# Gated linear attention with decay network and Strassen-Winograd gated MLP

A Trainium2 kernel in Tile, and a series of changes to it. Each change is traced through the code, then its result is given.

The kernel processes 4096 tokens as 32 chunks of 128. A first phase computes gates, keys, queries and their splits per block of two chunks and parks them in DRAM; `gla_chunk` then runs the chunked attention, and the last phase runs the gated MLP in four groups of eight chunks with Winograd's block products. Each step is a closure appended to `sch` with a time, and `run(sch)` turns the list into instructions, so the times give the code order. Tensor-engine products accumulate in PSUM, the scalar and vector engines make high and low parts, the sync queue carries most DMAs, and Tile derives the waits from tile accesses and buffer releases. At `turn` the pool `b2` and two PSUM pools are closed, and `d2` and `rsT` take over the space; a flag chooses an exact path when a decay is too steep.

## The kernel

This version passes the check below. Parts that the changes do not touch are left out, as marked.

~~~python
import math
from contextlib import ExitStack
import numpy as np
import concourse.bass as bass
import concourse.tile as tile
from concourse import mybir
from concourse.bass import ds
from concourse._compat import with_exitstack
F32 = mybir.dt.float32
F32R = mybir.dt.float32r
BF16 = mybir.dt.bfloat16
I32 = mybir.dt.int32
AF = mybir.ActivationFunctionType
ALU = mybir.AluOpType
AX = mybir.AxisListType
PSUM = bass.MemoryType.PSUM
DRAM = bass.MemoryType.DRAM
P = 128
NB = 8
L = 512
D = 512
NCH = NB * L // P
NBLK = NCH // 2
KC = D // P
DQ = 256
NH = 16
HD = 32
NR = 16
NE = 8
FF = 1408
NF = FF // P
EPS = 1e-5
KSCALE = float(HD) ** -0.5
KSLOT = ((0, 0, 3), (1, 0, 2), (2, 0, 1))
QSLOT = ((0, 1, 3), (0, 1, 2), (0, 1, 1))
DECAY_MIN = math.exp(-30.0)
# ... lines 37 to 43 left out
):
# ... lines 45 to 54 left out
    dram = ctx.enter_context(tc.tile_pool(name="dram", bufs=1, space=DRAM))
    xn_d = [dram.tile([P, D], F32, name=f"xn_d{i}") for i in range(NCH)]
    f_all = dram.tile([NB, L, D], F32, name="f_all")
    f_d = [f_all[i // 4, (i % 4) * P : (i % 4 + 1) * P, :] for i in range(NCH)]
    x2_d = [dram.tile([P, D], F32, name=f"x2_d{i}") for i in range(NCH)]
    kt_d = [dram.tile([2, P, DQ], F32, name=f"kt_d{i}") for i in range(NBLK)]
    qc_d = [dram.tile([2, P, 2, P], F32, name=f"qc_d{i}") for i in range(NBLK)]
    sp_d = [dram.tile([2, 3, 2, P, 2, P], BF16, name=f"sp_d{i}") for i in range(NBLK)]
    x_f = x.rearrange("b l d -> (b l) d")
    out_f = out.rearrange("b l d -> (b l) d")
    const = ctx.enter_context(tc.tile_pool(name="const", bufs=1))
    ca = const.tile([P, P + KC + KC * NR], F32, name="ca")
    ident, ln1 = ca[:, :P], ca[:, P : P + KC]
    g1raw = ca[:, P + KC :].rearrange("p (k r) -> p k r", r=NR)
    cb = const.tile([P, P + DQ + KC], F32, name="cb")
    mask, ln2 = cb[:, :P], cb[:, P + DQ :]
    bd = cb[:, P : P + DQ].rearrange("p (h e) -> p h e", e=HD)
    ln1k = const.tile([P, KC], F32, name="ln1k")
    neghalf = const.tile([P, NH], F32, name="neghalf")
    pool.memset(neghalf, -0.5)
    r2_all = const.tile([P, NCH], F32, name="r2_all")
    r2sq_all = const.tile([P, NCH], F32, name="r2sq_all")
    e_all = const.tile([P, NCH, 2], F32, name="e_all")
    ee_all = const.tile([P, NCH - 1, 2], F32, name="ee_all")
    flag = const.tile([1, 1], F32, name="flag")
    flag_i = const.tile([1, 1], I32, name="flag_i")
# ... lines 81 to 86 left out
    w2p = w2ctx.enter_context(tc.tile_pool(name="w2p", bufs=1, side="right", reuse_waits="tile"))
    w2t = {}
    for nm in ("v", "g", "o"):
        w2t[nm] = [w2p.tile([P, KC, D], F32R, tag=f"w{nm}{j}", name=f"w{nm}{j}") for j in ("h", "l")]
    w2src = {"v": (Wv, ln1), "g": (Wg, ln1), "o": (Wo, None)}
    def load_w2(sch, t, step, pl):
# ... lines 93 to 97 left out
        def dma():
            r["raw"] = pl.tile([P, D], F32, tag="raw", name="raw", bufs=4)
            sync.dma_start(out=r["raw"], in_=src[k * P : (k + 1) * P, :])
        def scale():
            if sc is not None:
                dve.tensor_scalar(r["raw"], r["raw"], sc[:, k : k + 1], None, ALU.mult)
        def mean():
            if nm == "v":
                r["mu"] = pl.tile([P, NH], F32, tag="wmu", name="wmu")
# ... lines 107 to 112 left out
        def split():
            dve.tensor_tensor(lo, r["raw"], hi.bitcast(F32), ALU.subtract)
# ... lines 115 to 118 left out
    w1p = p1.enter_context(tc.tile_pool(name="w1p", bufs=1))
    a2 = p1.enter_context(tc.tile_pool(name="a2", bufs=2))
    psT = p1.enter_context(tc.tile_pool(name="psT", bufs=2, space=PSUM))
    psM = p1.enter_context(tc.tile_pool(name="psM", bufs=4, space=PSUM))
    psS = p1.enter_context(tc.tile_pool(name="psS", bufs=2, space=PSUM))
    T1 = 25.45
    def bank(pl, name):
        return pl.tile([P, 512], F32, tag="b", name=name)
    Uw = [w1p.tile([P, KC, D], F32R, name=f"u{j}") for j in "hl"]
    F1w = [w1p.tile([P, KC, D], F32R, name=f"f1{j}") for j in "hl"]
    QKw = [w1p.tile([P, KC, D], F32R, name=f"qk{j}") for j in "hl"]
    Vw = [w1p.tile([P, KC, D], F32R, name=f"vt{j}") for j in "hl"]
    g1st = w1p.tile([P, KC, 3, 2, NR], F32R, name="g1st")
    f2st = w1p.tile([P, KC, 2, NE], F32R, name="f2st")
    g2st = w1p.tile([96, DQ], F32R, name="g2st")
    cc = w1p.tile([P, P + DQ + 2 + KC + NE + KC * NE], F32, name="cc")
# ... lines 135 to 137 left out
    ones2 = w1p.tile([2, 96], F32R, name="ones2")
    def weight_ops(sch):
        raws = {}
        def dma(src, w, k, tag):
            def go():
                if tag == "rr":
                    if k % 2 == 0:
                        raws["rr"] = a2.tile([P, 2, 512], F32, tag=tag, name="raw", bufs=1)
                    r = raws["rr"][:, k % 2]
                else:
                    r = a2.tile([P, 512], F32, tag=tag, name="raw", bufs=4 if tag == "raw" else 2)
                raws[id(w), k] = r
                sync.dma_start(out=r, in_=src[k * P : (k + 1) * P, :])
            return go
        def hi(w, k):
            return lambda: act.copy(w[0][:, k], raws[id(w), k])
        def lo(w, k):
            return lambda: dve.tensor_tensor(w[1][:, k], raws[id(w), k], w[0][:, k].bitcast(F32), ALU.subtract)
# ... lines 156 to 159 left out
            def go():
                for q, sc in ((0, ln1), (1, ln1k)):
                    c = slice(q * DQ, (q + 1) * DQ)
                    act.mul(w[0][:, k, c], raws[id(w), k][:, c], sc[:, k : k + 1])
            return go
        def qk_lo(w, k):
            def go():
                for q, sc in ((0, ln1), (1, ln1k)):
                    c = slice(q * DQ, (q + 1) * DQ)
                    dve.scalar_tensor_tensor(w[1][:, k, c], raws[id(w), k][:, c], sc[:, k : k + 1],
                                             w[0][:, k, c].bitcast(F32), ALU.mult, ALU.subtract)
# ... lines 171 to 185 left out
        def g1l():
            dve.tensor_tensor(g1st[:, :, :, 1, :], b3(g1raw), g1st[:, :, :, 0, :].bitcast(F32), ALU.subtract)
# ... lines 188 to 200 left out
    def ffn_block(sch, b, B):
# ... lines 202 to 204 left out
        def at(o, fn, o_end=None, o_beg=None, o_b1=None):
            if end and o_end is not None:
                o = o_end
            if b == 0 and o_beg is not None:
                o = o_beg
            if b == 1 and o_b1 is not None:
                o = o_b1 - T1
            sch.append((base + o, fn))
        r2b = r2_all[:, 2 * b : 2 * b + 2]
        def x_load():
            c["x"] = []
            for j in range(2):
                i = 2 * b + j
                xt = a2.tile([P, D], F32, tag=f"xt{j}", name=f"xt{j}")
                sync.dma_start(out=xt, in_=x_f[i * P : (i + 1) * P, :])
                c["x"].append(xt)
        def x_stats(js):
            if js[0] == 0:
                c["mv"] = a2.tile([P, 2, 2], F32, name="mv")
                c["ve"] = a2.tile([P, 2], F32, name="ve")
                c["rs"] = a2.tile([P, 2], F32, name="rs")
            for j in js:
                st = a2.tile([P, 6], F32, tag="st", name="st")
# ... lines 228 to 243 left out
        def x_r2():
            pool.tensor_tensor(r2b, c["ve"], neghalf[:, :2], ALU.pow)
        def r2_hi():
            c["r2s"] = a2.tile([P, 2, 2], F32R, name="r2s")
# ... lines 248 to 255 left out
        def r2_row():
            c["r2r"] = a2.tile([2, 2 * P], F32R, name="r2r", bufs=1)
            act.copy(c["r2r"], c["pr2"][:2, : 2 * P])
        def r2_bc():
            mm(c["pr2"][:96, 2 * P :], ones2, c["r2r"], start=True, stop=True)
# ... lines 261 to 281 left out
        at(-T1 + 22.7, r2_bc, None, 2.25, T1 + 0.91)
        def trans(key, src, j):
            def go():
                pt = c[key, j] = bank(psT, "p" + key)
                s = c[src][j]
                for k in range(KC):
                    nc.tensor.transpose(pt[:, k * P : (k + 1) * P], s[:, k * P : (k + 1) * P], ident)
            return go
        def x_hi(j):
            def go():
                if j == 0:
                    c["xh"] = a2.tile([P, KC, 2 * P], F32R, name="xh")
                    c["xl"] = a2.tile([P, KC, 2 * P], F32R, name="xl")
                act.copy(c["xh"][:, :, j * P : (j + 1) * P], c["xT", j].rearrange("p (k t) -> p k t", k=KC))
            return go
        def x_lo(j):
            def go():
                s = slice(j * P, (j + 1) * P)
                dve.tensor_tensor(c["xl"][:, :, s], c["xT", j].rearrange("p (k t) -> p k t", k=KC),
                                  c["xh"][:, :, s].bitcast(F32), ALU.subtract)
# ... lines 302 to 312 left out
        def z1s():
            c["zf"] = a2.tile([96, 2 * P], F32, name="zf", bufs=1)
            dve.tensor_copy(c["zf"], c["pr2"][:96, 2 * P :])
            dve.tensor_tensor(c["zf"], c["pz1"][:96, : 2 * P], c["zf"], ALU.mult)
        def z1h():
            c["zs"] = a2.tile([96, 2 * P], F32R, name="zs", bufs=1)
            act.copy(c["zs"], c["zf"])
        def z1l():
            dve.tensor_tensor(c["zs"][32:64], c["zf"][32:64], c["zs"][32:64].bitcast(F32), ALU.subtract)
# ... lines 322 to 325 left out
        for e in range(KC):
            def h_mm(e=e):
                if e == 0:
                    c["hh"] = a2.tile([P, KC, 2 * P], F32R, name="hh", bufs=1)
                    c["hl"] = a2.tile([P, KC, 2 * P], F32R, name="hl", bufs=1)
# ... lines 331 to 336 left out
            def h_relu(e=e):
                c["hr", e] = a2.tile([P, 2 * P], F32, tag="hr", name="hr")
                act.activation(c["hr", e], c["ph", e], AF.Relu, bias=b1c[:, e : e + 1], scale=1.0)
            def h_hi(e=e):
                act.copy(c["hh"][:, e], c["hr", e])
            def h_lo(e=e):
                dve.tensor_tensor(c["hl"][:, e], c["hr", e], c["hh"][:, e].bitcast(F32), ALU.subtract)
# ... lines 344 to 352 left out
        def z_min():
            c["z"] = a2.tile([P, 2, 2, P], F32, name="z", bufs=1)
# ... lines 355 to 357 left out
        def z_abs():
            c["zt"] = a2.tile([P, 4, P], F32, tag="zt", name="zt", bufs=1)
# ... lines 360 to 362 left out
        def z_exp():
            act.activation(c["zt"], c["zt"], AF.Exp, scale=-1.0)
# ... lines 365 to 367 left out
        def z_tot():
            z = c["z"]
            t = a2.tile([P, 4], F32, name="ztot", bufs=1)
            dve.tensor_reduce(t, z, AX.X, ALU.add)
            dve.scalar_tensor_tensor(z[:, :, 0], t, -0.5, z[:, :, 0], ALU.mult, ALU.add)
        def z_cum():
            c["cu"] = a2.tile([P, 4, P], F32, tag="zt", name="cu", bufs=1)
# ... lines 375 to 390 left out
        def lg_copy():
            c["lg"] = a2.tile([16, 2 * P], F32, name="lg", bufs=1)
# ... lines 393 to 397 left out
        def lg_get():
            c["l2"] = a2.tile([P, 2, 2, NE], F32, name="l2", bufs=1)
            dve.tensor_copy(c["l2"], c["plt"][:, :32].rearrange("p (j a e) -> p j a e", j=2, a=2))
        def lg_max():
            l2 = c["l2"]
            al = c["al"] = a2.tile([P, 2, NE], F32, name="al")
            dve.tensor_tensor(al, l2[:, :, 0, :], l2[:, :, 1, :], ALU.add)
            dve.tensor_tensor(al, al, b2c[:, None, :].to_broadcast([P, 2, NE]), ALU.add)
            m = c["m"] = a2.tile([P, 2], F32, name="smx")
# ... lines 407 to 427 left out
        def e_exp():
            for nm, sc in (("ep", 1.0 / 16.0), ("em", -1.0 / 16.0)):
                c[nm] = a2.tile([P, 2, 2, P], F32, name=nm, bufs=1)
                act.activation(c[nm].rearrange("p y j t -> p (y j) t"), c["cu"], AF.Exp, scale=sc)
        def e_get():
            dve.tensor_copy(e_all[:, 2 * b : 2 * b + 2, :], c["ep"][:, :, :, P - 1].rearrange("p y j -> p j y"))
        def qk_gate(a):
            if a == 0:
                c["qk"] = a2.tile([P, 2, 2, 2, P], F32, name="qk", bufs=1)
# ... lines 437 to 439 left out
        def sp_0():
            c["sp"] = a2.tile([P, 2, 3, 512], BF16, name="sp", bufs=1)
            act.copy(c["sp"][:, :, 0], qkv())
        def sp_1():
            c["rr"] = a2.tile([P, 2, 512], F32, tag="rr", name="rr", bufs=1)
            dve.tensor_tensor(c["rr"], qkv(), c["sp"][:, :, 0], ALU.subtract)
            dve.tensor_copy(c["sp"][:, :, 1], c["rr"])
        def sp_2():
            pool.tensor_tensor(c["sp"][:, :, 2], c["rr"], c["sp"][:, :, 1], ALU.subtract)
        q = pool if end else sync
        def qc_store():
            q.dma_start(out=qc_d[b].rearrange("j p y t -> p j (y t)"), in_=c["qk"][:, :, 0].rearrange("p j y t -> p j (y t)"))
# ... lines 452 to 460 left out
        def kt_copy():
            c["kt"] = a2.tile([P, 2, DQ], F32, name="kts", bufs=1)
            act.copy(c["kt"], c["pkt"].rearrange("p (j c) -> p j c", j=2))
        def kt_store():
            q.dma_start(out=kt_d[b].rearrange("j p c -> p j c"), in_=c["kt"])
# ... lines 466 to 479 left out
        for j in range(2):
# ... lines 481 to 485 left out
            def vx_a(j=j):
                va = a2.tile([P, D], F32, tag="va", name="va")
# ... lines 488 to 491 left out
            def v_hi(j=j):
                c["vh", j] = a2.tile([P, KC, P], F32R, tag="vh", name="vh")
                act.copy(c["vh", j], c["vT", j].rearrange("p (k t) -> p k t", k=KC))
            def v_lo(j=j):
                c["vl", j] = a2.tile([P, KC, P], F32R, tag="vl", name="vl")
# ... lines 497 to 502 left out
            def f_out(j=j):
                if end and j == 0:
                    c["fe"] = a2.tile([P, 2, D], F32, tag="qk", name="fe", bufs=1)
                fs = c["fs", j] = c["fe"][:, j] if end else a2.tile([P, D], F32, tag="fs", name="fs")
                act.copy(fs, c["pf", j])
            def f_store(j=j):
                (pool if b >= NBLK - 2 else sync).dma_start(out=f_d[2 * b + j], in_=c["fs", j])
# ... lines 510 to 524 left out
    def steepness():
        emin = a2.tile([P, 1], F32, name="emin")
        dve.tensor_reduce(emin, e_all, AX.XY, ALU.min)
        pt = bank(psS, "pmin")
        nc.tensor.transpose(pt[:1, :P], emin, ident)
        dve.tensor_reduce(flag, pt[:1, :P], AX.X, ALU.min)
        dve.tensor_scalar(flag, flag, DECAY_MIN, None, ALU.is_lt)
        dve.tensor_tensor(ee_all, e_all[:, : NCH - 1], e_all[:, 1:], ALU.mult)
    sch.append(((NBLK - 1) * T1 + 27.0, steepness))
    def warm_up():
        z = a2.tile([P, 2 * P], F32, tag="hr", name="warm")
# ... lines 536 to 544 left out
    p3a = p3x.enter_context(tc.tile_pool(name="p3a", bufs=1, reuse_waits="tile"))
    p2 = ExitStack()
    a2 = p2.enter_context(tc.tile_pool(name="b2", bufs=1, reuse_waits="tile"))
    psK = p3x.enter_context(tc.tile_pool(name="qsK", bufs=1, space=PSUM, reuse_waits="tile"))
    psM = p3x.enter_context(tc.tile_pool(name="qsM", bufs=2, space=PSUM, reuse_waits="tile"))
    psC = p3x.enter_context(tc.tile_pool(name="qsC", bufs=1, space=PSUM, reuse_waits="tile"))
    psT = p2.enter_context(tc.tile_pool(name="qsT", bufs=1, space=PSUM, reuse_waits="tile"))
    psO = p2.enter_context(tc.tile_pool(name="qsO", bufs=1, space=PSUM, reuse_waits="tile"))
# ... lines 553 to 555 left out
    X = NCH * T2
    def gla_chunk(sch, i, C):
# ... lines 558 to 564 left out
        def at(o, fn, o_end=None, o_pre=None):
            if i == NCH - 1 and o_end is not None:
                o = o_end
            if i == NCH - 2 and o_pre is not None:
                o = o_pre
            sch.append((base + o, fn))
        def load_x():
            if i == NCH - 1:
                c["xn"] = p3a.tile([P, D], F32, tag="mx", name="xn", bufs=2)
            else:
                c["xn"] = a2.tile([P, D], F32, tag="xn", name="xn", bufs=4)
            sync.dma_start(out=c["xn"], in_=xn_d[i])
        def load_s():
            c["ks"] = a2.tile([96, NE, 2, P], BF16, tag="ks", name="ks", bufs=2)
            c["qs"] = a2.tile([96, NE, 2, P], BF16, tag="qs", name="qs", bufs=2)
            v = sp_d[i // 2][i % 2].rearrange("s a (c h) y t -> s a c (h y t)", c=NR)
            for dst, a, slots in ((c["ks"], 1, KSLOT), (c["qs"], 0, QSLOT)):
                n = 0
                for s0, step, cnt in slots:
                    src = v[s0 : s0 + cnt, a] if step else v[s0 : s0 + 1, a].to_broadcast([cnt, NR, 2 * NE * P])
                    sync.dma_start(out=dst[n * NR : (n + cnt) * NR].rearrange("p h y t -> p (h y t)"), in_=src)
                    n += cnt
        def load_k():
            if not last:
                c["kt"] = a2.tile([P, DQ], F32, tag="kt", name="kt", bufs=2)
                sync.dma_start(out=c["kt"], in_=kt_d[i // 2][i % 2])
            if not first:
                c["qc"] = a2.tile([P, 2, P], F32, tag="qc", name="qc", bufs=2)
# ... lines 593 to 596 left out
        def trans(src):
            def go():
                c["pt"] = psT.tile([P, 512], F32, tag="b", name="pt")
                for k in range(KC):
                    nc.tensor.transpose(c["pt"][:, k * P : (k + 1) * P], c[src][:, k * P : (k + 1) * P], ident)
            return go
        def thi(key, bufs):
            def go():
                c[key + "h"] = a2.tile([P, KC, P], F32R, tag=key + "h", name=key + "h", bufs=bufs)
                act.copy(c[key + "h"], c["pt"].rearrange("p (k t) -> p k t", k=KC))
            return go
        def tlo(key, bufs):
            def go():
                c[key + "l"] = a2.tile([P, KC, P], F32R, tag=key + "l", name=key + "l", bufs=bufs)
                dve.tensor_tensor(c[key + "l"], c["pt"].rearrange("p (k t) -> p k t", k=KC),
                                  c[key + "h"].bitcast(F32), ALU.subtract)
            return go
        def proj(key, x, w):
            def go():
                ps = c[key] = psM.tile([P, 512], F32, tag="b", name=key)
                for k in range(KC):
                    mm3(ps, c[x + "h"][:, k], c[x + "l"][:, k], w[0][:, k], w[1][:, k], k == 0, k == KC - 1)
            return go
        at((6.3, 2.65, 4.85, 6.52, 6.55, 9.1)[min(i, 5)] - T2, trans("xn"))
        at((6.9, 3.22, 4.9, 6.53, 8.1, 9.6)[min(i, 5)] - T2, thi("x", 2))
        at((7.5, 3.23, 5.95, 6.9, 8.56, 10.6)[min(i, 5)] - T2, tlo("x", 2))
        at(0.0, proj("pv", "x", w2t["v"]))
        def v_a():
            c["v"] = a2.tile([P, D], F32, tag="v", name="v")
            act.activation(c["v"], c["pv"], AF.Copy, scale=r2sq)
        def v_b():
            c["vs"] = a2.tile([P, 3, D], BF16, tag="vs", name="vs", bufs=2)
            act.activation(c["vs"][:, 0], c["pv"], AF.Copy, scale=r2sq)
        def v_c():
            c["rv"] = a2.tile([P, D], F32, tag="rv", name="rv")
            dve.tensor_tensor(c["rv"], c["v"], c["vs"][:, 0], ALU.subtract)
        at((2.635, 4.5, 6.07, 2.65)[min(i, 3)], v_a)
        at((2.636, 4.55, 6.08, 3.2)[min(i, 3)], v_b)
        at((2.9, 4.7, 6.15, 4.7)[min(i, 3)], v_c)
        at((3.5, 5.7, 6.25, 5.7)[min(i, 3)], lambda: act.copy(c["vs"][:, 1], c["rv"]))
        at((4.0, 10.0, 8.1, 8.1, 10.15)[min(i, 4)], lambda: pool.tensor_tensor(c["vs"][:, 2], c["rv"], c["vs"][:, 1], ALU.subtract), 10.0)
        for y in range(2):
            def sc(y=y):
                ps = c["psc", y] = psC.tile([P, NE, P], F32, tag="b", name="psc")
                for h in range(NE):
                    mm(ps[:, h], c["ks"][:, h, y], c["qs"][:, h, y], start=True, stop=True)
            def am(y=y):
                c["am", y] = a2.tile([P, NE, P], F32, tag="am", name="am", bufs=2)
                dve.tensor_tensor(c["am", y], c["psc", y], maskb, ALU.mult)
            def a0(y=y):
                c["at", y] = a2.tile([P, 3, NE, P], BF16, tag="at", name="at", bufs=3)
                act.copy(c["at", y][:, 0], c["am", y])
            def rr(y=y):
                (pool if i > 1 or (i, y) == (1, 0) else dve).tensor_tensor(c["am", y], c["am", y], c["at", y][:, 0], ALU.subtract)
            def a1(y=y):
                act.copy(c["at", y][:, 1], c["am", y])
# ... lines 653 to 661 left out
        def g_a():
            c["gt"] = a2.tile([P, D], F32, tag="gt", name="gt", bufs=2)
# ... lines 664 to 666 left out
        if not last:
            def kvm():
                c["pk"] = psK.tile([P, 2, DQ], F32, tag="b", name="pk")
                for y in range(2):
                    mm(c["pk"][:, y], c["kt"][:, y * P : (y + 1) * P], c["v"][:, y * DQ : (y + 1) * DQ], start=True, stop=True)
            def kve():
                c["kv"] = a2.tile([P, 2, DQ], F32, tag="kv", name="kv")
# ... lines 674 to 677 left out
            def kvn():
                c["Sn"] = a2.tile([P, 2, DQ], F32, tag="S", name="S", bufs=2)
                for y in range(2):
                    act.activation(c["Sn"][:, y], c["kv"][:, y], AF.Copy, scale=ee_all[:, i, y : y + 1])
            at(9.55, kvm)
            at(T2 + 0.9, kve)
            at(T2 + 1.5, kvs)
            at(T2 + (2.1, 6.06, 5.6, 2.1)[min(i, 3)], kvn)
        def inter():
            if not first:
# ... lines 688 to 690 left out
        def av(y):
            def go():
                if y == 0:
                    c["po"] = psO.tile([P, 2, NE, 2, HD], F32, tag="b", name="po")
                a, vs = c["at", y], c["vs"]
                for hh in range(NE):
                    h = y * NE + hh
                    cs = slice(h * HD, (h + 1) * HD)
                    o = c["po"][:, y, hh]
                    mm(o, a[:, 0, hh], vs[:, 0:2, cs], start=(hh == 0), stop=False, skip_group_check=True)
                    mm(o, a[:, 1, hh], vs[:, 0:2, cs], start=False, stop=False, skip_group_check=True)
                    mm(o[:, 0], a[:, 2, hh], vs[:, 0, cs], start=False, stop=False, skip_group_check=True)
                for hh in range(NE):
                    cs = slice((y * NE + hh) * HD, (y * NE + hh + 1) * HD)
                    mm(c["po"][:, y, hh, 0], a[:, 0, hh], vs[:, 2, cs], start=False, stop=first and hh == NE - 1,
                       skip_group_check=True)
# ... lines 707 to 710 left out
        def n_o1():
            c["o1"] = a2.tile([P, 2, NE, HD], F32, tag="o1", name="o1")
            act.activation(c["o1"], c["po"][:, :, :, 1], AF.Copy, scale=r2)
        def n_oc():
            c["oc"] = a2.tile([P, D], F32, tag="oc", name="oc")
            dve.scalar_tensor_tensor(c["oc"].rearrange("p (y h e) -> p y h e", y=2, h=NE), c["po"][:, :, :, 0], r2, c["o1"],
                                     ALU.mult, ALU.add)
        def n_sq():
            c["sq"] = a2.tile([P, D], F32, tag="o1", name="sq")
            act.activation(c["sq"], c["oc"], AF.Square)
        def n_yg():
            c["yg"] = a2.tile([P, D], F32, tag="yg", name="yg")
            dve.tensor_tensor(c["yg"], c["oc"], c["gt"], ALU.mult)
        def n_vr():
            c["vr"] = a2.tile([P, NH], F32, tag="vr", name="vr", bufs=2)
            dve.tensor_reduce(c["vr"], v3(c["sq"]), AX.X, ALU.add)
            dve.tensor_scalar(c["vr"], c["vr"], 1.0 / HD, EPS, ALU.mult, ALU.add)
        def n_rs():
            c["rs"] = a2.tile([P, NH], F32, tag="rs", name="rs", bufs=2)
# ... lines 730 to 736 left out
        at(T2 + (7.7 if i else 10.905), n_yg, T2 + 5.05)
# ... lines 738 to 740 left out
        at(2 * T2 + (6.0, 5.7, 5.7, 2.6)[min(i, 3)], trans("y"), T2 + 11.8, 2 * T2 + 4.7)
        at(2 * T2 + (6.05, 6.0, 6.0, 3.8)[min(i, 3)], thi("y", 1), T2 + 12.3, 2 * T2 + 4.75)
        at(2 * T2 + (6.1, 6.3, 6.3, 5.3)[min(i, 3)], tlo("y", 1), T2 + 12.8, 2 * T2 + 5.0)
        at(2 * T2 + 10.4, proj("pw", "y", w2t["o"]), T2 + 14.8, 2 * T2 + 6.6)
        def x2():
            if i == NCH - 1:
                c["x2"] = c["xn"]
            elif i == NCH - 2:
                c["x2"] = p3a.tile([P, D], F32, tag="mx", name="x2", bufs=2)
            else:
                c["x2"] = a2.tile([P, D], F32, tag="x2", name="x2")
            dve.tensor_tensor(c["x2"], c["pw"], c["xn"], ALU.add)
        def x2_store():
            sync.dma_start(out=x2_d[i], in_=c["x2"])
        at(2 * T2 + 13.05, x2, T2 + 15.1, 2 * T2 + 12.9)
        if i >= NCH - 2:
            sch.append((X + (15.5 if i == NCH - 1 else 13.0), x2_store))
        else:
            at(2 * T2 + 14.5, x2_store)
    bgc = a2.tile([P, D], F32, name="bgc")
    sch, C = [(-2.0 * T2, lambda: sync.dma_start(out=bgc, in_=bg.partition_broadcast(P)))], {}
    for i in range(NCH):
        gla_chunk(sch, i, C)
    NSB = 4
    TA, TW = 9.1, 5.22
    TB = NF * (TA + TW)
    base3 = X + 17.5
    d2p = {}
    SLOT = {"A11": 2, "A12": 3, "A22": 0, "S1": 5, "S2": 4, "S3": 6, "S4": 7}
    HOME = {"A11": "wvh", "S2": "wvl", "A12": "wgh", "S3": "wgl", "A22": "woh", "S4": "wol"}
    ORDER = ("A11", "S2", "A12", "S3", "S1", "A22", "S4")
    BM = {"B22": 0, "B11": 1, "B21": 2, "T1": 3, "T2": 4, "T3": 5, "T4": 6}
    rows128 = lambda d, i: d[i * P : (i + 1) * P, :]
    S, Bm = [{} for _ in range(NSB)], {}
    def x_prep(sch, s, times, dS):
        c = S[s]
        c["R"] = {}
        def x_load(t):
            def go():
                c["mx", t] = p3a.tile([P, D], F32, tag="mx", name="mx", bufs=2)
                sync.dma_start(out=c["mx", t], in_=x2_d[8 * s + t])
            return go
        def x_sq(t):
            def go():
                c["ms", t] = p3a.tile([P, 1], F32, tag="ms", name="ms", bufs=2)
                if t % 4 not in c["R"]:
                    c["R"][t % 4] = p3a.tile([P, 8, 2, P], F32, tag="R", name="R", bufs=4)
                sq = c["R"][t % 4][:, 4:6].rearrange("p a b t -> p (a b t)")
                act.activation(sq, c["mx", t], AF.Square, accum_out=c["ms", t])
            return go
        def x_ms(t):
            return lambda: dve.tensor_scalar(c["ms", t], c["ms", t], 1.0 / D, EPS, ALU.mult, ALU.add)
        def x_r(t):
            return lambda: pool.tensor_tensor(c["ms", t], c["ms", t], neghalf[:, :1], ALU.pow)
        def x_n(t):
            return lambda: dve.tensor_scalar(c["mx", t], c["mx", t], c["ms", t], None, ALU.mult)
        def x_T(t):
            def go():
                pt = c["mpt", t] = (d2p["T"].tile([P, 512], F32, tag="T", name="mpt") if s else psT.tile([P, 512], F32, tag="b", name="mpt"))
                for k in range(KC):
                    nc.tensor.transpose(pt[:, k * P : (k + 1) * P], c["mx", t][:, k * P : (k + 1) * P], ident)
            return go
        def x_R(t):
            def go():
                r = c["R"][t % 4][:, 2:4] if t < 4 else c["R"][t % 4][:, 0:2]
                r = r.rearrange("p a b t -> p (a b) t")
                for k in range(KC):
                    act.activation(r[:, k if t < 4 else k ^ 2], c["mpt", t][:, k * P : (k + 1) * P], AF.Copy, scale=ln2[:, k : k + 1])
            return go
        def x_S(p, n):
            def go():
                r = c["R"][p]
                o, a, b, op = ((5, 1, 0, ALU.add), (6, 2, 1, ALU.subtract), (4, 5, 2, ALU.subtract), (7, 3, 4, ALU.subtract))[n]
                dve.tensor_tensor(r[:, o], r[:, a], r[:, b], op)
            return go
        for n, t in enumerate((0, 4, 1, 5, 2, 6, 3, 7)):
            for u, fn in zip(times(n), (x_load(t), x_sq(t), x_ms(t), x_r(t), x_n(t), x_T(t), x_R(t))):
                sch.append((u, fn))
            if t > 3:
                for i, d in enumerate(dS):
                    sch.append((u + d, x_S(t - 4, i)))
    def a_conv(sch, s, m, p, th, tl, eng):
        c = S[s]
        r = lambda: c["R"][p][:, SLOT[m]]
        cs = slice(p * P, (p + 1) * P)
        def hi():
            if m not in c:
                pl, tag = (w2p, HOME[m]) if m in HOME else (p3a, "S1")
                c[m] = pl.tile([P, 2, 2, 512], F32R, tag=tag, name=m)
            act.copy(c[m][:, 0, :, cs], r())
        def lo():
            eng.tensor_tensor(c[m][:, 1, :, cs], r(), c[m][:, 0, :, cs].bitcast(F32), ALU.subtract)
        sch.append((th, hi))
        sch.append((tl, lo))
    def b_ops(sch, g, times):
        f = g % NF
        c = Bm[g] = {}
        def dma():
            if g > 1:
                c["raw"] = d2p["br"].pop() if d2p["br"] else d2p["d2"].tile([P, 1024], F32, tag="br", name="br", bufs=2)
                c["raw"] = c["raw"].rearrange("p (a m) -> p a m", a=4)
            elif g == 1:
                c["t"], c["raw"] = (S[0]["R"][p][:, 1:5].rearrange("p a b t -> p a (b t)") for p in (2, 3))
            else:
                c["all"] = p3a.tile([P, 8, 2 * P], F32, tag="R", name="br0", bufs=4)
                c["raw"], c["t"] = c["all"][:, :4], c["all"][:, 4:]
            sync.dma_start(out=c["raw"].rearrange("p a m -> p (a m)"), in_=W123[f, :, :1024])
        def adds():
            if g > 1:
                c["t"] = d2p["d2"].tile([P, 4, 2 * P], F32, tag="bt", name="bt")
            w, t = c["raw"], c["t"]
            dve.tensor_tensor(t[:, 0], w[:, 0], w[:, 2], ALU.subtract)
            dve.tensor_tensor(t[:, 2], w[:, 1], w[:, 0], ALU.subtract)
            dve.tensor_tensor(t[:, 1], w[:, 1], t[:, 0], ALU.subtract)
            dve.tensor_tensor(t[:, 3], w[:, 3], t[:, 1], ALU.subtract)
        def part(n):
            return (c["raw"][:, 1:], slice(0, 3)) if n == 0 else (c["t"], slice(3, 7))
        def hi(n):
            def go():
                if n == 0:
                    pl = d2p["d2"] if g % 2 else p3a
                    for j in "hl":
                        c[j] = pl.tile([P, 7, 2 * P], F32R, tag=f"b{j}{g % 2}", name=f"b{j}")
                src, s = part(n)
                act.copy(c["h"][:, s], src)
            return go
        def lo(n):
            def go():
                src, s = part(n)
                pool.tensor_tensor(c["l"][:, s], src, c["h"][:, s].bitcast(F32), ALU.subtract)
            return go
        for u, fn in zip(times, (dma, adds, hi(0), hi(1), lo(0), lo(1))):
            sch.append((u, fn))
    def ab_ops(sch, s, f, t0):
# ... lines 875 to 877 left out
        def prod(dst, a, m, start):
            def go():
                if a == "A11":
                    e["X"] = psK.tile([P, 512], F32, tag="b", name="X")
                if a == "S2":
                    e["Y"] = psM.tile([P, 512], F32, tag="b", name="Y")
                if a == "S1":
                    e["Z"] = d2p["T"].tile([P, 512], F32, tag="Z", name="Z") if g else psC.tile([P, 2, 512], F32, tag="b", name="Z")[:, 0]
                o, i = e[dst], BM[m]
                for k in range(2):
                    bh, bl = (b[j][:, i, k * P : (k + 1) * P] for j in "hl")
                    ah, al = c[a][:, 0, k], c[a][:, 1, k]
                    mm(o, bh, ah, start=start and k == 0, stop=False, skip_group_check=True)
                    mm(o, bh, al, start=False, stop=False, skip_group_check=True)
                    mm(o, bl, ah, start=False, stop=k == 1, skip_group_check=True)
            return go
        def tmp(n):
            if g:
                e[n] = d2p["d2"].tile([P, 512], F32, tag=n, name=n)
# ... lines 897 to 900 left out
        def u(h):
            return c["u"][:, f, h]
        def p1c():
            act.copy(tmp("P1"), e["X"])
        def u2():
            dve.tensor_tensor(tmp("U2"), e["P1"], e["Y"], ALU.add)
        def sa1():
            if f == 0:
                c["u"] = d2p["d2"].tile([P, NF, 2, 512], F32, tag="u", name="u")
            act.activation(u(0), e["X"], AF.Silu)
        def u3():
            dve.tensor_tensor(tmp("U3"), e["P1"], e["Y"], ALU.add)
        def c22():
            dve.tensor_tensor(e["U3"], e["U3"], e["Z"], ALU.add)
        def c21():
            dve.tensor_tensor(e["P1"], e["P1"], e["Y"], ALU.add)
        def sa2():
            act.activation(u(1), e["P1"], AF.Silu)
        def c12():
            dve.tensor_tensor(e["U2"], e["U2"], e["Z"], ALU.add)
        def gate(h):
            return lambda: dve.tensor_tensor(u(h), u(h), e["U3" if h else "U2"], ALU.mult)
        ops = (prod("X", "A11", "B11", True), prod("Y", "S2", "T2", True), prod("X", "A12", "B21", False),
               prod("Y", "S3", "T3", False), prod("Z", "S1", "T1", True), prod("Y", "A22", "T4", False),
               prod("Z", "S4", "B22", False), p1c, u2, sa1, u3, c22, c21, sa2, c12, gate(1), gate(0))
        times = (0.0, 1.3, 2.6, 3.9, 5.2, 6.5, 7.8, 1.35, 2.65, 3.95, 5.25, 6.55, 7.85, 8.6, 9.15, 9.2, 9.25)
        if g == 0:
            o = X - t0
            times = [o + x for x in (3.1, 8.0, 5.5, 12.5, 9.0, 15.3, 15.4, 3.75, 8.1, 14.92, 12.95, 12.96, 15.41, 15.5, 15.51, 15.6, 15.7)]
        elif g == 1:
            o = X - t0
            times = [o + x for x in (15.0, 15.7, 15.6, 15.9, 15.8, 16.0, 16.1, 15.1, 15.71, 15.65, 15.91, 15.95, 16.01, 16.05, 16.15, 16.2, 16.3)]
        for o, fn in zip(times, ops):
            sch.append((t0 + o, fn))
    def wo_ops(sch, s, f, t0):
        c = S[s]
        e = {}
        def w_dma():
            e["w"] = d2p["w2r"].pop() if d2p["w2r"] else d2p["d2"].tile([P, 512], F32, tag="w2r", name="w2r")
            sync.dma_start(out=e["w"], in_=W123[f, :, 1024:])
        def w_hi():
            e["wh"] = d2p["d2"].tile([P, 512], F32R, tag="w2h", name="w2h", bufs=2)
            act.copy(e["wh"], e["w"])
        def w_lo():
            e["wl"] = d2p["d2"].tile([P, 512], F32R, tag="w2l", name="w2l", bufs=2)
            dve.tensor_tensor(e["wl"], e["w"], e["wh"].bitcast(F32), ALU.subtract)
        def u_hi(h):
            def go():
                e["uh", h] = d2p["d2"].tile([P, 512], F32R, tag="uh", name="uh", bufs=3)
                act.copy(e["uh", h], c["u"][:, f, h])
            return go
        def u_lo(h):
            def go():
                e["ul", h] = d2p["d2"].tile([P, 512], F32R, tag="ul", name="ul", bufs=3)
                dve.tensor_tensor(e["ul", h], c["u"][:, f, h], e["uh", h].bitcast(F32), ALU.subtract)
            return go
        def wo(h):
            def go():
                if f == 0:
                    for t in range(4 * h, 4 * h + 4):
                        if t == 2:
                            pair = psC.tile([P, 2, 512], F32, tag="b", name="mo23")
                        if t in (2, 3):
                            c["po", t] = pair[:, t - 2]
                        else:
                            pl, tag = {0: (psK, "b"), 1: (psM, "b"), 4: (psM, "b"), 5: (d2p["T"], "o"),
                                       6: (d2p["T"], "Z"), 7: (d2p["T"], "T")}[t]
                            c["po", t] = pl.tile([P, 512], F32, tag=tag, name=f"mo{t}")
                for t in range(4):
                    s_ = slice(t * P, (t + 1) * P)
                    mm3(c["po", 4 * h + t], e["uh", h][:, s_], e["ul", h][:, s_], e["wh"], e["wl"], f == 0, f == NF - 1)
            return go
        for o, fn in ((-TW, w_dma), (-3.6, w_hi), (-3.0, w_lo), (-TW + 0.1, u_hi(0)), (-TW + 0.2, u_lo(0)), (-2.5, u_hi(1)),
                      (-2.4, u_lo(1)), (0.0, wo(0)), (2.6, wo(1))):
            sch.append((t0 + o, fn))
    def f_ops(sch, s, t, tl, tw):
        c = S[s]
# ... lines 978 to 980 left out
        def f_load():
            if t % 2 == 0:
                c["fr"] = p3a.tile([P, 4, 512], F32, tag="R", name="fr", bufs=4)
            k = 2 * (t % 2)
            e["xg"], e["fg"] = c["fr"][:, k], c["fr"][:, k + 1]
            e["fx"] = p3a.tile([P, D], F32, tag="mx", name="fx", bufs=2)
# ... lines 987 to 989 left out
        def f_silu():
            act.activation(e["fg"], e["fg"], AF.Silu)
# ... lines 992 to 994 left out
        def f_o():
            dve.tensor_tensor(e["fg"], c["po", t], e["fg"], ALU.mult)
        def f_s():
            (dve if end and t > 5 else pool).tensor_tensor(e["xg"], e["xg"], e["fg"], ALU.add)
        def f_st():
            sync.dma_start(out=rows128(out_f, i), in_=e["xg"])
        for u, fn in ((tl, f_load), (tl + 3.3, f_silu), (tl + 3.9, f_mul), (tw - 5.2 + 0.65 * (t + 1), f_o),
                      (tw - 4.6 + 0.65 * (t + 1), f_s), (tw - 3.0 + (1.25 if not end else 0.65) * (t + 1), f_st)):
            sch.append((u, fn))
    x_prep(sch, 0, lambda n: [(13.0 + n) * T2 + o for o in (-6.0, 1.0, 1.1, 3.0, 5.35, T2 - 0.05, T2 + 0.3)], (0.9, 0.9, 0.9, 0.9))
    b_ops(sch, 0, [11.0 * T2 + o for o in (0.0, 8.0, 9.0, 9.3, 9.8, T2)])
    p3 = ExitStack()
    def turn():
        p2.close()
        d2p["d2"] = p3.enter_context(tc.tile_pool(name="d2", bufs=1, reuse_waits="tile"))
        for tag, n, w in (("br", 2, 1024), ("w2r", 1, 512)):
            d2p[tag] = [d2p["d2"].tile([P, w], F32, tag=tag, name=tag, bufs=n) for _ in range(n)]
        d2p["T"] = p3.enter_context(tc.tile_pool(name="rsT", bufs=1, space=PSUM, reuse_waits="tile"))
    sch.append((X + 14.9, turn))
    for m, th, tl in zip(ORDER, (0.0, 4.85, 0.9, 5.5, 4.9, 15.0, 15.2), (0.3, 6.0, 1.5, 6.2, 6.1, 15.05, 15.25)):
        for p in range(4):
            a_conv(sch, 0, m, p, X + th + 0.01 * p, X + tl + 0.01 * p, dve)
    for s in range(NSB):
        Bs = base3 + s * TB
        Ws = Bs + NF * TA
        for f in range(NF):
            t0 = Bs + TA * f
            ab_ops(sch, s, f, t0)
            g = s * NF + f + 1
            if g < NSB * NF:
                b_ops(sch, g, [t0 + o for o in (-8.6, 3.4, 2.0, 4.8, 2.8, 5.8)] if g > 1 else [X + o for o in (9.0, 11.0, 14.91, 14.93, 14.92, 14.94)])
# ... lines 1026 to 1029 left out
        if s < NSB - 1:
            x_prep(sch, s + 1, lambda n: [Bs + TA * (n + 1) + o for o in (0.0, 4.0, 7.9, 8.0, TA + 1.9, TA + 3.85, TA + 4.85)],
                   (1.1, 2.4, 3.7, TA - 2.95))
            for k in range(28):
                a_conv(sch, s + 1, ORDER[k % 7], k // 7, Ws + 0.3 + 0.6 * k, Ws + 0.7 + 0.6 * k, pool if k % 2 else dve)
    sch.append((base3 + NSB * TB - 20.0, lambda: dve.tensor_copy(flag_i, flag)))
    run(sch)
    p3.close()
# ... lines 1038 to 1040 left out
    with tc.If(steep > 0):
        with ExitStack() as ps:
            exact_path(ps, tc, x, Wqk, Wkg1, Wkg2, bkg2, Wv, Wg, bg, Wo, W123, c_ind,
                       f_all, ident, ln1, ln1k, ln2, bd, neghalf, out)
def exact_path(ctx, tc, x, Wqk, Wkg1, Wkg2, bkg2, Wv, Wg, bg, Wo, W123, c_ind,
               f_all, ident, ln1, ln1k, ln2, bd, neghalf, out):
    nc = tc.nc
    sync, act, dve, pool, mm = nc.sync, nc.scalar, nc.vector, nc.gpsimd, nc.tensor.matmul
    wp = ctx.enter_context(tc.tile_pool(name="xw", bufs=1))
    sb = ctx.enter_context(tc.tile_pool(name="xs", bufs=1))
    tp = ctx.enter_context(tc.tile_pool(name="xt", bufs=2))
    psA = ctx.enter_context(tc.tile_pool(name="xpa", bufs=4, space=PSUM))
    psO = ctx.enter_context(tc.tile_pool(name="xpo", bufs=1, space=PSUM))
    def bank():
        return psA.tile([P, 512], F32, tag="b", name="xb")
    def load(src, n, scale, name):
        w = wp.tile([P, KC, n], F32, name=name)
        sync.dma_start(out=w, in_=src.rearrange("(k p) n -> p k n", p=P))
        if scale is not None:
            for k in range(KC):
                dve.tensor_scalar(w[:, k], w[:, k], scale[:, k : k + 1], None, ALU.mult)
        return w
    wqk = load(Wqk, 2 * DQ, None, "xwqk")
# ... lines 1064 to 1070 left out
    wg2 = wp.tile([NR, DQ], F32, name="xwg2")
    sync.dma_start(out=wg2, in_=Wkg2)
    bkc = wp.tile([P, 2], F32, name="xbkc")
    for y in range(2):
        sync.dma_start(out=bkc[:, y : y + 1], in_=bkg2[y * P : (y + 1) * P][:, None])
    bgc = wp.tile([P, D], F32, name="xbg")
    sync.dma_start(out=bgc, in_=bg.partition_broadcast(P))
    w13 = wp.tile([P, 2, NF, KC, P], F32, name="xw13")
    w2 = wp.tile([P, NF, D], F32, name="xw2")
# ... lines 1080 to 1086 left out
    ind = wp.tile([P, NR], F32, name="xind")
    sync.dma_start(out=ind, in_=c_ind)
    bsum = bd[:, :, 0]
    sel = wp.tile([P, NR, NR, NE], F32, name="xsel")
# ... lines 1091 to 1100 left out
    def rsqrt(v, n):
        pool.tensor_tensor(v, v, neghalf[:, :n], ALU.pow)
    with tc.For_i(0, NB, 1) as b:
# ... lines 1104 to 1106 left out
        xs = sb.tile([P, 4, D], F32, name="xx")
        xT = sb.tile([P, KC, L], F32, name="xxT")
        for t in range(4):
# ... lines 1110 to 1112 left out
            st = tp.tile([P, 6], F32, name="xst")
            dve.bn_stats(st, xt)
            mv = tp.tile([P, 2], F32, name="xmv")
            dve.bn_aggr(mv, st)
            r = tp.tile([P, 2], F32, name="xr")
# ... lines 1118 to 1124 left out
            x1 = tp.tile([P, D], F32, tag="tmp", name="x1")
# ... lines 1126 to 1129 left out
        z1s = sb.tile([NR, L], F32, name="xz1")
        act.copy(z1s, z1[:NR])
        qT = sb.tile([P, L], F32, name="xqT")
        kT = sb.tile([P, L], F32, name="xkT")
        aT = sb.tile([P, L], F32, name="xaT")
        vT = sb.tile([P, L], F32, name="xvT")
        po = [psO.tile([P, 512], F32, tag=f"o{t}", name=f"xo{t}") for t in range(4)]
        for y in range(2):
# ... lines 1138 to 1143 left out
            z = tp.tile([P, L], F32, tag="tmp", name="xz")
# ... lines 1145 to 1150 left out
            for eh in range(2):
                pv = bank()
                wvv = wv.rearrange("p k (y h s e) -> p k y s e h", y=2, h=NE, s=2)
                wvs = tp.tile([P, KC, P], F32, tag="tmp", name="xwvs")
# ... lines 1155 to 1157 left out
                for el in range(NR):
# ... lines 1159 to 1161 left out
                    kv = tp.tile([P, L], F32, tag="kv", name="xkv")
                    dve.tensor_tensor(kv, pb, kT, ALU.mult)
                    sc = tp.tile([P, L], F32, tag="sc", name="xsc")
# ... lines 1165 to 1171 left out
        for t in range(4):
# ... lines 1173 to 1175 left out
            gt = tp.tile([P, D], F32, tag="tmp", name="xgt")
# ... lines 1177 to 1179 left out
            mu = tp.tile([P, NH], F32, name="xmu")
            dve.tensor_reduce(mu, pv, AX.X, ALU.add)
            dve.tensor_scalar(mu, mu, 1.0 / HD, None, ALU.mult)
            oc = tp.tile([P, NH, HD], F32, tag="kv", name="xoc")
            dve.tensor_tensor(oc, pv, mu[:, :, None].to_broadcast([P, NH, HD]), ALU.subtract)
            sq = tp.tile([P, NH, HD], F32, tag="sc", name="xsq")
# ... lines 1186 to 1190 left out
            yy = tp.tile([P, D], F32, tag="sc", name="xy")
            dve.tensor_tensor(yy, oc.rearrange("p h e -> p (h e)"), gt, ALU.mult)
            yT = tp.tile([P, KC, P], F32, tag="kv", name="xyT")
# ... lines 1194 to 1198 left out
            ms = tp.tile([P, 1], F32, name="xms")
            sq2 = tp.tile([P, D], F32, tag="tmp", name="xsq2")
# ... lines 1201 to 1205 left out
        pm = [psO.tile([P, 512], F32, tag=f"o{t}", name=f"xm{t}") for t in range(4)]
        for f in range(NF):
# ... lines 1208 to 1211 left out
            u = tp.tile([P, L], F32, tag="kv", name="xu")
# ... lines 1213 to 1216 left out
        for t in range(4):
            rows = slice(t * P, (t + 1) * P)
            ft = tp.tile([P, D], F32, tag="tmp", name="xf")
            sync.dma_start(out=ft, in_=fb[rows, :])
            act.activation(ft, ft, AF.Silu)
            xt = tp.tile([P, D], F32, tag="kv", name="xr0")
# ... lines 1223 to 1228 left out
_CHP = np.arange(DQ).reshape(2, NE, NR).transpose(0, 2, 1).reshape(-1)
def _prepare(inputs):
    g = {k: np.ascontiguousarray(np.asarray(v)) for k, v in inputs.items()}
    A = lambda n: g["L0_attn_" + n]
# ... lines 1233 to 1243 left out
    return {
# ... lines 1245 to 1259 left out
        "pk_c": np.concatenate([ones, np.tile(g2, (P // NR, 1)), bk.reshape(2, P).T, rows(Fn("b1")), rep(Fn("b2")),
# ... lines 1261 to 1263 left out
def kernel(**inputs):
# ... lines 1265 to 1269 left out
    for name, a in _prepare(inputs).items():
        a = np.ascontiguousarray(a)
        arrays[f"in_{name}_dram"] = a
        args.append(nc.dram_tensor(f"in_{name}_dram", a.shape, mybir.dt.from_np(a.dtype), kind="ExternalInput").ap())
    args.append(nc.dram_tensor("out_0_dram", (NB, L, D), F32, kind="ExternalOutput").ap())
# ... lines 1275 to 1279 left out
~~~

## The check

Each version is built for the chip and then run in the instruction-level simulator with its race detector on. The run must end, and the outputs must be finite and agree with the reference within bounds. A version can fail by a data race (a PSUM bank conflict among them), a semaphore race, a deadlock, NaN or inf, wrong values, a read of memory that it has not written, or a refusal by the build. The simulator fills memory that was never written with NaN and refuses most reads of bytes that still belong to an earlier tile. Tile gives a tile its slot at its first write; tiles of one tag take their slots in the order in which the code first writes them, while other ready work may be reordered; a deadlock over slots is found when the kernel is built.

## Change 1, to the kernel above

~~~diff
--- before.py
+++ after.py
@@ -569,10 +569,7 @@
                 o = o_pre
             sch.append((base + o, fn))
         def load_x():
-            if i == NCH - 1:
-                c["xn"] = p3a.tile([P, D], F32, tag="mx", name="xn", bufs=2)
-            else:
-                c["xn"] = a2.tile([P, D], F32, tag="xn", name="xn", bufs=4)
+            c["xn"] = a2.tile([P, D], F32, tag="xn", name="xn", bufs=4)
             sync.dma_start(out=c["xn"], in_=xn_d[i])
         def load_s():
             c["ks"] = a2.tile([96, NE, 2, P], BF16, tag="ks", name="ks", bufs=2)
@@ -734,7 +731,7 @@
         at(T2 + (6.55 if i else 4.45), n_o1, T2 + 3.7)
         at(T2 + (7.1 if i else 4.6), n_oc, T2 + 4.2)
         at(T2 + (8.0 if i else 5.915), n_sq, T2 + 4.8)
-        at(T2 + (7.7 if i else 10.905), n_yg, T2 + 5.05)
+        at(T2 + (7.7 if i else 10.905), n_yg, T2 + 4.8)
         at(T2 + (8.55 if i else 5.955), n_vr, T2 + 5.4)
         at(T2 + (10.05 if i else 10.05), n_rs, T2 + 6.1)
         at(T2 + (10.1 if i else 10.91), n_y, T2 + 9.1)
~~~

The change loads the last chunk's `xn` from the `a2` tag `xn` instead of `p3a`'s `mx`, and moves that chunk's `n_yg` from T2 + 5.05 to T2 + 4.8. Two things are to be checked: whether `c["xn"]` of the last chunk stays valid through `x2` and `x2_store` relative to `p2.close()` in `turn`, and whether `n_yg` still runs after `c["oc"]` and `c["gt"]` are complete.

`turn` stands at X + 14.9. It runs `p2.close()`, which ends pool `b2`, and opens `d2` with `reuse_waits="tile"` in the space given back. The last chunk's `x2` stands at T2 + 15.1 after its base, which is X + 15.1. Through `c["x2"] = c["xn"]` it reads and overwrites `c["xn"]`, and `x2_store` reads it at X + 15.5. That tile is now one of the four 2 KB `xn` buffers of `b2`, so two uses lie behind the close.

The handover of those bytes to `d2` waits for the release of `xn`. The release waits for `x2` and then `x2_store`. In code order both stand behind the handover and behind `d2`'s first writes, `hi(0)` at X + 14.91 and `sa1` at X + 14.92.

`n_yg` at T2 + 4.8 still follows `n_oc` at T2 + 4.2. The times of `gt`'s writers are not printed, and nothing here rests on them.

Verdict: it deadlocks.

Result: the version deadlocked.

~~~text
DeadlockException: Deadlock detected!
  line 1272, in kernel: with _tile.TileContext(nc) as tc:
~~~

## Change 2, to the kernel above

~~~diff
--- before.py
+++ after.py
@@ -752,9 +752,9 @@
             dve.tensor_tensor(c["x2"], c["pw"], c["xn"], ALU.add)
         def x2_store():
             sync.dma_start(out=x2_d[i], in_=c["x2"])
-        at(2 * T2 + 13.05, x2, T2 + 15.1, 2 * T2 + 12.9)
+        at(2 * T2 + 13.05, x2, T2 + 15.1, 2 * T2 + 6.7)
         if i >= NCH - 2:
-            sch.append((X + (15.5 if i == NCH - 1 else 13.0), x2_store))
+            sch.append((X + (15.5 if i == NCH - 1 else 7.5), x2_store))
         else:
             at(2 * T2 + 14.5, x2_store)
     bgc = a2.tile([P, D], F32, name="bgc")
@@ -764,7 +764,7 @@
     NSB = 4
     TA, TW = 9.1, 5.22
     TB = NF * (TA + TW)
-    base3 = X + 17.5
+    base3 = X + 12.4
     d2p = {}
     SLOT = {"A11": 2, "A12": 3, "A22": 0, "S1": 5, "S2": 4, "S3": 6, "S4": 7}
     HOME = {"A11": "wvh", "S2": "wvl", "A12": "wgh", "S3": "wgl", "A22": "woh", "S4": "wol"}
@@ -926,10 +926,10 @@
         times = (0.0, 1.3, 2.6, 3.9, 5.2, 6.5, 7.8, 1.35, 2.65, 3.95, 5.25, 6.55, 7.85, 8.6, 9.15, 9.2, 9.25)
         if g == 0:
             o = X - t0
-            times = [o + x for x in (3.1, 8.0, 5.5, 12.5, 9.0, 15.3, 15.4, 3.75, 8.1, 14.92, 12.95, 12.96, 15.41, 15.5, 15.51, 15.6, 15.7)]
+            times = [o + x for x in (3.1, 9.0, 5.5, 12.5, 8.0, 20.2, 21.5, 3.75, 9.1, 14.92, 12.95, 12.96, 21.55, 22.3, 22.85, 22.9, 22.95)]
         elif g == 1:
             o = X - t0
-            times = [o + x for x in (15.0, 15.7, 15.6, 15.9, 15.8, 16.0, 16.1, 15.1, 15.71, 15.65, 15.91, 15.95, 16.01, 16.05, 16.15, 16.2, 16.3)]
+            times = [o + x for x in (14.93, 22.8, 24.1, 25.4, 26.7, 28.0, 29.3, 20.25, 24.15, 25.45, 26.75, 28.05, 29.35, 30.1, 30.65, 30.7, 30.75)]
         for o, fn in zip(times, ops):
             sch.append((t0 + o, fn))
     def wo_ops(sch, s, f, t0):
@@ -1011,7 +1011,7 @@
             d2p[tag] = [d2p["d2"].tile([P, w], F32, tag=tag, name=tag, bufs=n) for _ in range(n)]
         d2p["T"] = p3.enter_context(tc.tile_pool(name="rsT", bufs=1, space=PSUM, reuse_waits="tile"))
     sch.append((X + 14.9, turn))
-    for m, th, tl in zip(ORDER, (0.0, 4.85, 0.9, 5.5, 4.9, 15.0, 15.2), (0.3, 6.0, 1.5, 6.2, 6.1, 15.05, 15.25)):
+    for m, th, tl in zip(ORDER, (0.0, 4.95, 0.9, 5.5, 4.85, 15.0, 15.2), (0.3, 6.1, 1.5, 6.8, 6.0, 15.05, 15.25)):
         for p in range(4):
             a_conv(sch, 0, m, p, X + th + 0.01 * p, X + tl + 0.01 * p, dve)
     for s in range(NSB):
@@ -1022,7 +1022,7 @@
             ab_ops(sch, s, f, t0)
             g = s * NF + f + 1
             if g < NSB * NF:
-                b_ops(sch, g, [t0 + o for o in (-8.6, 3.4, 2.0, 4.8, 2.8, 5.8)] if g > 1 else [X + o for o in (9.0, 11.0, 14.91, 14.93, 14.92, 14.94)])
+                b_ops(sch, g, [max(t0 + o, X + 14.95) for o in (-8.6, 3.4, 2.0, 4.8, 2.8, 5.8)] if g > 1 else [X + o for o in (8.5, 12.9, 14.91, 14.935, 14.92, 14.94)])
         for f in range(NF):
             wo_ops(sch, s, f, Ws + TW * f)
         for t in range(8):
~~~

The change moves the second-last chunk's `x2` and store earlier, lowers `base3` to X + 12.4, and retimes the first two `ab_ops` blocks, the `b_ops` from `g == 1` on and some `a_conv` steps. Two things are to be checked: whether every read of `X`, `Y` and `Z` in those blocks falls between the intended products, and whether the `g == 1` DMA into `S[0]["R"][3]` follows the `a_conv` reads of the slots it covers.

In times after X, block `g == 0` uses `X` as `A11` 3.1, `p1c` 3.75, `A12` 5.5, `sa1` 14.92. `Y` goes `S2` 9.0, `u2` 9.1, `S3` 12.5, `u3` 12.95, `A22` 20.2, `c21` 21.55, and `Z` goes `S1` 8.0, `c22` 12.96, `S4` 21.5, `c12` 22.85. Block `g == 1` has 14.93, 20.25, 24.1, 25.45 on `X`; 22.8, 24.15, 25.4, 26.75, 28.0, 29.35 on `Y`; 26.7, 28.05, 29.3, 30.65 on `Z`. Products and reads alternate, so each read sees its sum. The second `X` takes `psK`'s only buffer after `sa1`.

The DMA fills slots 1 to 4 of `R[3]` at X + 8.5. `A11`, `A12` and `S2` lie in slots 2, 3 and 4, and their `lo` steps for p = 3 stand at X + 0.33, 1.53 and 6.13. No `SLOT` entry names slot 1. `A22` and `S4`, converted from X + 15.0 and X + 15.2, lie in slots 0 and 7, outside the view. The clamp to X + 14.95 keeps every use of `d2p["br"]` behind `turn` at X + 14.9.

Verdict: it passes the check.

Result: the version passed the check.

## Change 3, to the kernel above

~~~diff
--- before.py
+++ after.py
@@ -743,9 +743,7 @@
         at(2 * T2 + (6.1, 6.3, 6.3, 5.3)[min(i, 3)], tlo("y", 1), T2 + 12.8, 2 * T2 + 5.0)
         at(2 * T2 + 10.4, proj("pw", "y", w2t["o"]), T2 + 14.8, 2 * T2 + 6.6)
         def x2():
-            if i == NCH - 1:
-                c["x2"] = c["xn"]
-            elif i == NCH - 2:
+            if i >= NCH - 2:
                 c["x2"] = p3a.tile([P, D], F32, tag="mx", name="x2", bufs=2)
             else:
                 c["x2"] = a2.tile([P, D], F32, tag="x2", name="x2")
~~~

The change gives the last chunk's `x2` a tile of its own from `p3a`'s tag `mx`, where it formerly wrote its sum over `c["xn"]`. Two things are to be checked: whether one of the two `mx` buffers is free for that tile while `c["xn"]` is still to be read, and whether the later `mx` tiles of `x_prep` can get their slots after its `x2_store`.

Tag `mx` has `bufs=2` in `p3a`. The first `x_prep` reads its last `mx` tile in `x_T` at 21 * T2 - 0.05, long before X = 32 * T2. At X + 12.9 one buffer holds the last chunk's `xn`, and the second-last chunk's `x2` takes the other. Its last reader is `x2_store` at X + 13.0. The new tile is first written at X + 15.1, behind that store, so one of two buffers comes free for it. The same `tensor_tensor` is the read that `xn` was held for, so `xn` needs no third buffer.

The last chunk's `x2_store` at X + 15.5 reads the new tile. The next `x_prep` starts its loads at `Bs + TA * (n + 1)` with `Bs` = X + 17.5, which is X + 26.6 for the first and X + 35.7 for the second. By then `xn` was released by `x2` at X + 15.1 and the sum by its store, so both buffers can be handed on. `p3a` belongs to `p3x`, so `p2.close()` at X + 14.9 touches neither tile, and `x2_d[i]` receives the same sum.

Verdict: it passes the check.

Result: the version passed the check.

## Change 4, on top of change 2

~~~diff
--- before.py
+++ after.py
@@ -805,12 +805,12 @@
                 r = c["R"][t % 4][:, 2:4] if t < 4 else c["R"][t % 4][:, 0:2]
                 r = r.rearrange("p a b t -> p (a b) t")
                 for k in range(KC):
-                    act.activation(r[:, k if t < 4 else k ^ 2], c["mpt", t][:, k * P : (k + 1) * P], AF.Copy, scale=ln2[:, k : k + 1])
+                    act.activation(r[:, k], c["mpt", t][:, k * P : (k + 1) * P], AF.Copy, scale=ln2[:, k : k + 1])
             return go
         def x_S(p, n):
             def go():
                 r = c["R"][p]
-                o, a, b, op = ((5, 1, 0, ALU.add), (6, 2, 1, ALU.subtract), (4, 5, 2, ALU.subtract), (7, 3, 4, ALU.subtract))[n]
+                o, a, b, op = ((4, 0, 1, ALU.add), (6, 2, 0, ALU.subtract), (5, 4, 2, ALU.subtract), (7, 3, 5, ALU.subtract))[n]
                 dve.tensor_tensor(r[:, o], r[:, a], r[:, b], op)
             return go
         for n, t in enumerate((0, 4, 1, 5, 2, 6, 3, 7)):
~~~

The change makes `x_R` write the blocks of `t >= 4` in plain `k` order and gives `x_S` new source and destination slots in `R`. Two things are to be checked: whether `SLOT` names the slots where `A22`, `S1` and `S2` now lie when `a_conv` reads them, and whether the `1:5` views of `R` reused by `b_ops` for `g == 1` cover only blocks already converted.

`x_R` for `t >= 4` fills slots 0 and 1. In plain `k` order, k = 0 and 1 (block A21) land in slot 0 and k = 2 and 3 (block A22) in slot 1. The new `x_S` puts A21 + A22, which is S1, into slot 4 and S1 - A11, which is S2, into slot 5. `SLOT` still reads `"A22": 0, "S1": 5, "S2": 4`, so `a_conv` converts A21 as `A22`, S2 as `S1` and S1 as `S2`.

`Y` then starts from S1 times `T2` and later adds A21 times `T4`, and `Z` starts from S2 times `T1`. `u2`, `u3`, `c22`, `c21` and `c12` all read `Y` or `Z`; only `X` stays right. `gate(0)` multiplies by `U2` and `gate(1)` by `U3`, so both halves are wrong in every block.

The `1:5` views are written at X + 8.5 and X + 12.9, after the reads of slots 2 to 4 end at X + 6.13. They also destroy the real A22 in slot 1 of two tiles, a second fault, but no `a_conv` reads slot 1. The wrong operands decide: the outputs are wrong values.

Verdict: it gives wrong values.

Result: the version gave wrong values.

~~~text
output 0 (8, 512, 512): relative error 5.422e+00 (under 2e-2 is asked for); farthest at (3, 130, 209): -15695.953125 for 86.08468627929688
~~~

## Change 5, to the kernel above

~~~diff
--- before.py
+++ after.py
@@ -840,7 +840,7 @@
                 c["raw"] = d2p["br"].pop() if d2p["br"] else d2p["d2"].tile([P, 1024], F32, tag="br", name="br", bufs=2)
                 c["raw"] = c["raw"].rearrange("p (a m) -> p a m", a=4)
             elif g == 1:
-                c["t"], c["raw"] = (S[0]["R"][p][:, 1:5].rearrange("p a b t -> p a (b t)") for p in (2, 3))
+                c["t"], c["raw"] = (S[0]["R"][p][:, 2:6].rearrange("p a b t -> p a (b t)") for p in (2, 3))
             else:
                 c["all"] = p3a.tile([P, 8, 2 * P], F32, tag="R", name="br0", bufs=4)
                 c["raw"], c["t"] = c["all"][:, :4], c["all"][:, 4:]
~~~

The change shifts the views of `S[0]["R"][2]` and `S[0]["R"][3]` that `b_ops` uses for `g == 1` from slots 1–4 to slots 2–5. Two things are to be checked: whether `a_conv` has finished reading `S1` in slot 5 before the DMA and `adds` write there, and whether `A22` and `S4` in slots 0 and 7 stay intact until their own conversions.

`S1` lies in slot 5, and its `a_conv` times are 4.9 and 6.1. For p = 2 and 3, `hi` reads it at X + 4.92 and 4.93 and `lo` at X + 6.12 and 6.13. The DMA into `c["raw"]`, which is `R[3]`, stands at X + 9.0, and `adds` writes `c["t"]`, which is `R[2]`, at X + 11.0. These are writes into the very tiles that `lo` reads, so Tile makes them wait for it. Slots 2, 3 and 4 hold `A11`, `A12` and `S2`, whose last `lo` steps stand at X + 0.33, 1.53 and 6.03. `x_S` read its slots for the last time at 21 * T2 + 1.2, and X is 32 * T2.

`A22` is converted from slot 0 at X + 15.0 and 15.05, `S4` from slot 7 at X + 15.2 and 15.25. The view `2:6` has 4 slots of 256 floats, exactly the 1024 columns of `W123[f, :, :1024]`, so the DMA ends with slot 5. `adds` writes `t[:, 0]` to `t[:, 3]`, the same four slots. Neither write reaches slot 0 or 7, and both blocks are intact when converted.

Verdict: it passes the check.

Result: the version passed the check.

## Change 6, on top of change 3

~~~diff
--- before.py
+++ after.py
@@ -738,9 +738,9 @@
         at(T2 + (8.55 if i else 5.955), n_vr, T2 + 5.4)
         at(T2 + (10.05 if i else 10.05), n_rs, T2 + 6.1)
         at(T2 + (10.1 if i else 10.91), n_y, T2 + 9.1)
-        at(2 * T2 + (6.0, 5.7, 5.7, 2.6)[min(i, 3)], trans("y"), T2 + 11.8, 2 * T2 + 4.7)
-        at(2 * T2 + (6.05, 6.0, 6.0, 3.8)[min(i, 3)], thi("y", 1), T2 + 12.3, 2 * T2 + 4.75)
-        at(2 * T2 + (6.1, 6.3, 6.3, 5.3)[min(i, 3)], tlo("y", 1), T2 + 12.8, 2 * T2 + 5.0)
+        at(2 * T2 + (6.0, 5.7, 5.7, 2.6)[min(i, 3)], trans("y"), T2 + 11.8, 2 * T2 + 3.6)
+        at(2 * T2 + (6.05, 6.0, 6.0, 3.8)[min(i, 3)], thi("y", 1), T2 + 12.3, 2 * T2 + 4.3)
+        at(2 * T2 + (6.1, 6.3, 6.3, 5.3)[min(i, 3)], tlo("y", 1), T2 + 12.8, 2 * T2 + 4.75)
         at(2 * T2 + 10.4, proj("pw", "y", w2t["o"]), T2 + 14.8, 2 * T2 + 6.6)
         def x2():
             if i >= NCH - 2:
@@ -750,9 +750,9 @@
             dve.tensor_tensor(c["x2"], c["pw"], c["xn"], ALU.add)
         def x2_store():
             sync.dma_start(out=x2_d[i], in_=c["x2"])
-        at(2 * T2 + 13.05, x2, T2 + 15.1, 2 * T2 + 12.9)
+        at(2 * T2 + 13.05, x2, T2 + 17.4, 2 * T2 + 9.3)
         if i >= NCH - 2:
-            sch.append((X + (15.5 if i == NCH - 1 else 13.0), x2_store))
+            sch.append((X + (17.46 if i == NCH - 1 else 12.0), x2_store))
         else:
             at(2 * T2 + 14.5, x2_store)
     bgc = a2.tile([P, D], F32, name="bgc")
~~~

The change moves the second-last chunk's `trans("y")`, `thi`, `tlo`, `x2` and store earlier, and the last chunk's `x2` and store to X + 17.4 and X + 17.46. Two things are to be checked: whether the two `psM` buffers serve `pw` of the last chunk and the `Y` tiles of the first two `ab_ops` blocks without a circular wait, and whether `c["y"]` is complete before the earlier `trans("y")`.

`psM` has `bufs=2`. From X + 6.6 on, the first writes in question stand as follows: `pw` of the second-last chunk 6.6, the first `Y` 8.0, `pw` of the last chunk 14.8, the second `Y` 15.7. `x2` at X + 9.3 frees the first `pw` for the second. `c21` at X + 15.41 frees the first `Y` for the second. `c21` needs the `A22` product at 15.3 and the conversion at 15.0, whose home `woh` is free once `pw`'s product at 14.8 has read it. None of these steps needs the last `x2` at X + 17.4, so no circle forms. That `x2` touches only `psM` and `p3a`, which `turn` leaves open, and its `mx` buffer is freed by the store at X + 12.0.

`n_y` of the second-last chunk stands at T2 + 10.1 after its base, and `trans("y")` now at 2 * T2 + 3.6. `kvm` at 9.55 feeds `kve` at T2 + 0.9, so T2 exceeds 8.65 and `trans` comes more than 2 later. `thi` at 4.3 and `tlo` at 4.75 follow it, and the last chunk's `trans("y")` wants the single `pt` buffer only at X + 11.8.

Verdict: it passes the check.

Result: the version passed the check.

## Change 7, on top of change 3

~~~diff
--- before.py
+++ after.py
@@ -739,7 +739,7 @@
         at(T2 + (10.05 if i else 10.05), n_rs, T2 + 6.1)
         at(T2 + (10.1 if i else 10.91), n_y, T2 + 9.1)
         at(2 * T2 + (6.0, 5.7, 5.7, 2.6)[min(i, 3)], trans("y"), T2 + 11.8, 2 * T2 + 4.7)
-        at(2 * T2 + (6.05, 6.0, 6.0, 3.8)[min(i, 3)], thi("y", 1), T2 + 12.3, 2 * T2 + 4.75)
+        at(2 * T2 + (6.05, 6.0, 6.0, 3.8)[min(i, 3)], thi("y", 1), T2 + 12.3, 2 * T2 + 4.5)
         at(2 * T2 + (6.1, 6.3, 6.3, 5.3)[min(i, 3)], tlo("y", 1), T2 + 12.8, 2 * T2 + 5.0)
         at(2 * T2 + 10.4, proj("pw", "y", w2t["o"]), T2 + 14.8, 2 * T2 + 6.6)
         def x2():
~~~

The change moves `thi("y", 1)` of the second-last chunk from 2 * T2 + 4.75 to 2 * T2 + 4.5 and leaves its `trans("y")` and `tlo("y", 1)` in place. Two things are to be checked: whether `c["pt"]` is the tile holding the transposed `y` when `thi` reads it, and whether the single `yh` buffer has been released by the preceding chunk's `proj("pw", ...)`.

For chunk 30, `trans("xn")` sets `c["pt"]` at 29 * T2 + 9.1 and `trans("y")` sets it anew at 32 * T2 + 4.7. `thi("y", 1)` now stands at 32 * T2 + 4.5, in front of the second, so it reads the tile of `trans("xn")`. This late read keeps that tile in the one buffer of tag `b` in `qsT` until `thi` has run.

`yh` also has one buffer, and chunk 29's `proj("pw", ...)` at 31 * T2 + 10.4 stands ahead of chunk 30's `thi`. But T2 exceeds 8.65, since `kvm` at 9.55 feeds `kve` at T2 + 0.9. So chunk 28's `trans("y")` at 30 * T2 + 2.6 and chunk 29's at 31 * T2 + 2.6 come in between, and both need the held `pt` buffer: one slot, none free. Without it their `thi` steps cannot write `yh`. Tiles of `yh` are first written in the order 28, 29, 30, so chunk 30's `thi` waits for theirs, and they wait for the buffer it holds.

The build deadlocks.

Verdict: it deadlocks.

Result: the version deadlocked.

~~~text
DeadlockException: Deadlock detected!
Tile pt_11904 (needed by I-11905, InstMatmult from kernel.py::601) is waiting for a slot of tag 'b' of pool 'qsT' (bufs=1); all of that tag's slots are held by pt_11849.
Tile qc_12035 (needed by I-12036, InstDMACopy from kernel.py::593) is waiting for a slot of tag 'qc' (without tag= or offset=, a tile's tag is its name) of pool 'b2' (bufs=2); all of that tag's slots are held by qc_11626, qc_11817.
If the tiles on a line above must be live at the same time, raise bufs= for their tag or give some of them another tag.
  line 1273, in kernel: with _tile.TileContext(nc) as tc:
~~~
